# A change to a kernel

A Trainium2 kernel in raw Bass. Each change is traced through the code before it is run; then its result is given, and at the end why.

## The inputs

From the reference program:

~~~python
kernel_name = 'mk_seq_preln_d1_jaxref_r8_f1b352'
~~~

The reference program's inputs, by name, type and shape:

~~~text
L0_attn_x: float32 [8, 512, 128]
L0_attn_g: float32 [1]
L0_attn_uv_w: float32 [640, 128]
L0_attn_gamma: float32 [2, 128]
L0_attn_beta: float32 [2, 128]
L0_attn_w_rel: float32 [255]
L0_attn_o_w: float32 [128, 256]
L0_attn_res_scale: float32 [128]
L0_ffn_gamma: float32 [128]
L0_ffn_beta: float32 [128]
L0_ffn_Wr: float32 [128, 8]
L0_ffn_br: float32 [8]
L0_ffn_W1: float32 [8, 128, 512]
L0_ffn_b1: float32 [8, 512]
L0_ffn_W2: float32 [8, 512, 128]
L0_ffn_b2: float32 [8, 128]
~~~

## The kernel

This version passes the check below. Parts that the changes do not touch are left out, as marked.

~~~python
import concourse.bass as bass
from concourse import mybir
from contextlib import ExitStack
BATCH, L, D, S, E = 8, 512, 128, 128, 256
NE, F, TOPK = 8, 512, 2
P = 128
T = L // P
NT = BATCH * T
ROWS = BATCH * L
REGION = ROWS + P
SLOTS = NE * REGION + P
NSLOT = 16
FIRST, OLD = 5, 6
NA = FIRST * L * TOPK // P - (NE - 1)
NB1 = (OLD * L * TOPK - NA * P + NE * (P - 1)) // P
NBLK = ROWS * TOPK // P + NE - 1
NB = NBLK - NA
# ... lines 18 to 24 stand in the diff
XN_AT, ROUTER_AT, EXP_AT, PREFIX_AT, COUNT_AT = 3, 5, 7, 8, 10
SCATTER_AT, TAILS_AT, ADD_AT, RES_AT = 11, 29, 61, 4
WROW = F + D + T
def build_layer(nc, x, g, uv_w, gamma, beta, w_rel, o_w, res_scale, ffn_gamma, ffn_beta,
                Wr, br, W1, b1, W2, b2, rope_cos, rope_sin, out):
    f32, f32r, u32, i32 = mybir.dt.float32, mybir.dt.float32r, mybir.dt.uint32, mybir.dt.int32
# ... lines 31 to 35 left out
    w_long = nc.dram_tensor("w_long", [1, 3 * P], f32).ap()
    NREL = w_rel.shape[1]
    ctx = ExitStack()
    with ctx:
        def sb(name, shape, dt=f32):
            return ctx.enter_context(nc.sbuf_tensor(name, shape, dt))
        def sem(name):
            return ctx.enter_context(nc.semaphore(name))
        def ps(name, shape):
            return ctx.enter_context(nc.psum_tensor(name, shape, f32))
        B_xT, B_m = ps("B_xT", [P, 512]), ps("B_m", [P, 512])
# ... lines 47 to 52 left out
        ones = sb("ones", [P, P])
        before = sb("before", [P, P])
        minus_half = sb("minus_half", [P, 2 * T])
        iota8 = sb("iota8", [P, NE])
        region8 = sb("region8", [P, NE])
        upto = sb("upto", [P, 2 * NE, 2 * NE])
        eye8 = sb("eye8", [P, NE, NE])
        blk_id = sb("blk_id", [P, NBLK])
        blk128 = sb("blk128", [P, NBLK])
        dest = sb("dest", [P, TOPK, T])
        zrow = sb("zrow", [P, RW])
# ... lines 64 to 68 left out
        w_last = sb("w_last", [P, 1])
        ident_r = sb("ident_r", [P, P], f32r)
        gb = sb("gb", [P, 2, 2])
        g_col = sb("g_col", [P, 1])
        cosT = sb("cosT", [P, L])
        sinT = sb("sinT", [P, L])
        res_rep = sb("res_rep", [P, D])
        fg_col = sb("fg_col", [P, 1])
        fb_col = sb("fb_col", [P, 1])
        br_rep = sb("br_rep", [P, NE])
        wr_sb = sb("wr_sb", [P, NE])
        W1s = sb("W1s", [P, NE, WROW])
        W2s = sb("W2s", [P, NE * F])
        b1_rows = sb("b1_rows", [NE * T, P])
        b1_min = sb("b1_min", [P, NE * T])
        c_rows = sb("c_rows", [2 * NE + 1, D])
        d_b1 = W1s[:, :, F:]
        x_all = sb("x_all", [P, NT, D])
        acc = sb("acc", [P, NT, D])
        own = acc[0:2 * NE + 1, NT - NE:, :]
# ... lines 89 to 95 left out
        rg = sb("rg", [P, T])
        mrg = sb("mrg", [P, T])
# ... lines 98 to 109 left out
        w_row = th_u[0:1, 0:3 * P]
# ... lines 111 to 113 left out
        w_skew = s_rel[:, :, :].rearrange("p k l -> p (k l)")[:, 0:2 * P]
# ... lines 115 to 136 left out
        selcum = sb("selcum", [P, NE], f32r)
        ones_r = sb("ones_r", [P, P], f32r)
        before_r = sb("before_r", [P, P], f32r)
# ... lines 140 to 148 left out
        taken = sb("taken", [P, NE + 1])
# ... lines 150 to 170 left out
        yd = sb("yd", [P, 2, D])
        yb = u2[:, :, :].rearrange("p q l -> p (q l)").rearrange("p (n d) -> p n d", n=NSLOT)
        fin = [x_all[:, b * T * TOPK:(b + 1) * T * TOPK, :].rearrange("p (t k) d -> p t k d", k=TOPK) for b in range(4)]
        fin += [w.rearrange("p k l -> p (k l)").rearrange("p (t k d) -> p t k d", t=T, k=TOPK)
                for w in (gbase[:, :, :], th_v[:, :].rearrange("p (k l) -> p k l", k=2))]
        fin += [v2[:, q, :, :].rearrange("p t (k d) -> p t k d", k=TOPK) for q in range(2)]
# ... lines 177 to 184 stand in the diff
        s_c_ps, s_c_rows, s_d_ps, s_d = sem("c_rows_ps"), sem("c_rows_ready"), sem("d_ps"), sem("d_ready")
        x_loaded = sem("x_loaded")
        ln1_step, ln1_var, ln1_rstd = sem("ln1_step"), sem("ln1_var"), sem("ln1_rstd")
        mr1_ready, rg_ready, xs_ready, z_ready, res_step = sem("mr1_ready"), sem("rg_ready"), sem("xs_ready"), sem("z_ready"), sem("res_step")
        xT_ps, xT_ready, xT_split = sem("xT_ps"), sem("xT_ready"), sem("xT_split")
        proj_ps, silu_done = sem("proj_ps"), sem("silu_done")
        scaled, rope_step = sem("base_scaled"), sem("rope_step")
        s_ps, k_step = sem("scores_ps"), sem("k_step")
        av_ps, gated, ow_ps, x1_ready = sem("av_ps"), sem("gated"), sem("ow_ps"), sem("x1_ready")
        ln2_step, ln2_var, ln2_rstd = sem("ln2_step"), sem("ln2_var"), sem("ln2_rstd")
        sc2_ready, xs2_ready, acc_ready = sem("sc2_ready"), sem("xs2_ready"), sem("acc_ready")
        xn_copied = (sem("xn_copied_even"), sem("xn_copied_odd"))
        xnT_ps, xnT_ready, logit_ps = sem("xnT_ps"), sem("xnT_ready"), sem("logit_ps")
        soft_step, exp_done = sem("softmax_step"), sem("exp_done")
        top_step, prefix_ps, pos_step = sem("top_step"), sem("prefix_ps"), sem("pos_step")
        scattered = (sem("scattered_even"), sem("scattered_odd"))
# ... lines 201 to 208 left out
        y_ps, yd_ready, y_ready = sem("y_ps"), sem("yd_ready"), sem("y_ready")
        fin_loaded = [sem(f"fin_loaded{b}") for b in range(BATCH)]
        half_loaded = [sem(f"half_loaded{h}") for h in range(2)]
        late_loaded = [sem(f"late_loaded{h}") for h in range(2)]
        fin_step, half_step = sem("fin_step"), sem("half_step")
        stored = sem("stored")
        takes_wait = {e.engine: sem(f"takes_wait_{n}") for n, e in
                      enumerate((nc.vector, nc.gpsimd, nc.sync, nc.scalar))}
        block = ctx.enter_context(nc.Block())
        def after(eng, s, value):
            if not isinstance(value, int) or value > 0:
                eng.wait_ge(s, value)
        def tok(b):
            return bass.ds(b * T, T)
        def apart(eng):
            eng.sem_inc(takes_wait[eng.engine], 1)
# ... lines 225 to 231 stand in the diff
        def puts_below(k, end):
            return 16 * len(range(k, end, NSLOT))
        def y2_rows(b):
            return y2[b * L * TOPK:(b + 1) * L * TOPK, :].rearrange("(t p k) d -> p t (k d)", p=P, k=TOPK)
        def out_rows(b):
            return out[b, :, :].rearrange("(t p) d -> p t d", p=P)
        def zero_tails(eng, experts):
            for e in experts:
                row = eng.value_load(tail_pos[0:1, e:e + 1], min_val=0, max_val=SLOTS - 2 * P)
                eng.dma_start(slots[bass.ds(row, P), :], zrow[:, :]).then_inc(tails, 16)
        @block.sync
        def _(sp):
            def load_x(b):
                if b > 0:
                    sp.wait_ge(x_loaded, 16 * b)
                sp.dma_start(x_all[:, b * T:(b + 1) * T, :],
# ... lines 248 to 268 stand in the diff
            sp.dma_start(slots[NE * REGION:SLOTS, :], zrow[:, :]).then_inc(dump_zeroed, 16)
            def copy_rows(b):
                sp.wait_ge(xs2_ready, b + 1)
                after(sp, scattered[b % 2], 16 * TOPK * T * (b // 2))
                sp.dma_start(rows[:, b % 2, 1, :, 0:D], rows[:, b % 2, 0, :, 0:D]).then_inc(xn_copied[b % 2], 16)
            for b in range(BATCH - 1):
                copy_rows(b)
            def load_block(n):
                k = n % NSLOT
                row = sp.value_load(row_tab[0:1, n:n + 1], min_val=0, max_val=SLOTS - P)
                sp.dma_start(xb[:, k, :], slots[bass.ds(row, P), :]).then_inc(blk_loaded[k], 16)
            sp.wait_ge(tabA_step, TABA)
            sp.wait_ge(scattered[0], 16 * TOPK * T * ((FIRST + 1) // 2))
            sp.wait_ge(scattered[1], 16 * TOPK * T * (FIRST // 2))
# ... lines 283 to 305 left out
            for k in range(NSLOT):
                sp.wait_ge(blk_stored[k], puts_below(k, NBLK))
# ... lines 308 to 318 left out
        @block.gpsimd
# ... lines 320 to 356 stand in the diff
                pool.tensor_tensor(rs1[:, :, :], pw1[:, :, :],
                                   minus_half[:, :].rearrange("p (a t) -> p a t", a=2),
                                   ALU.pow).then_inc(ln1_rstd, 1)
            def residual(b, q):
                pool.wait_ge(z_ready, b + 1)
                pool.tensor_tensor(z[:, q % 2], z[:, q % 2], res_rep[:, :].unsqueeze(1).broadcast_to([P, T, D]),
                                   ALU.mult).then_inc(res_step, 1)
                pool.wait_ge(res_step, 2 * b + 1)
                after(pool, x1_ready, b)
                pool.tensor_tensor(res[:, :, :], z[:, q % 2], x_all[:, tok(b), :], ALU.add).then_inc(res_step, 1)
# ... lines 367 to 371 left out
            def scatter_tile(b, q, c):
                if c == 0:
                    pool.wait_ge(pos_step, POS * (b + 1))
                    pool.wait_ge(soft_step, SOFT * (b + 1))
                    pool.wait_ge(xn_copied[b % 2], 16 * (b // 2 + 1))
                pool.indirect_dma_start(
                    out=slots, out_offset=bass.IndirectOffsetOnAxis(ap=pos[:, q % 2, c:c + 1], axis=0),
                    in_=rows[:, q % 2, c // T, c % T, :], in_offset=None).then_inc(scattered[b % 2], 16)
# ... lines 380 to 385 stand in the diff
                if r is not None:
# ... lines 387 to 394 stand in the diff
                    residual(a, q)
# ... lines 396 to 407 left out
            for n in range(NBLK):
                put(n)
                if SCATTER_AT <= n < SCATTER_AT + TOPK * T:
                    scatter_tile(BATCH - 1, BATCH - 1, n - SCATTER_AT)
        @block.scalar
# ... lines 413 to 431 stand in the diff
                after(act, proj_ps, 3 * b - 3)
                nc.scalar.activation(xT[:, q % 2, 0, :], B_xT[:, :], ACT.Copy).then_inc(xT_ready, 1)
            def silu(b, n, q):
# ... lines 435 to 439 left out
                if n == 2:
                    after(act, av_ps, b - 1)
                o, ps = ((base2[:, :], B_xT), (u2[:, q % 2, :], B_uv),
                         (v2[:, q % 2, :, :].rearrange("p t e -> p (t e)"), B_uv))[n]
                nc.scalar.activation(o, ps[:, :], ACT.Silu).then_inc(silu_done, 1)
# ... lines 445 to 467 stand in the diff
                apart(act)
                tile_affine(lambda t: z[:, q % 2, t, :], lambda t: x_all[:, bass.ds(b * T + t, 1), :].rearrange("p a d -> p (a d)"),
                            rs1[:, 0, :], mr1).then_inc(z_ready, 1)
            def squares(b, j):
                act.wait_ge(s_ps, 4 * b + j + 1)
                after(act, k_step, 8 * b + 2 * j - 2)
                after(act, s_ld_last, 0 if b else 16)
                nc.scalar.activation(s_rel[:, j % 2, :], B_S[:, j % 2, :], ACT.Relu, bias=w_last[:, :]).then_inc(k_step, 1)
                if j == 0:
                    after(act, av_ps, b)
# ... lines 478 to 484 stand in the diff
                    nc.scalar.activation(gbase[:, k, :], base2[:, :], ACT.Identity, bias=gb[:, 1, k:k + 1],
                                         scale=gb[:, 0, k:k + 1]).then_inc(scaled, 1)
            def residual_of_ffn(i):
                act.wait_ge(sc2_ready, i // T + 1)
                act.wait_ge(xs2_ready, i // T + 1)
                nc.scalar.activation(acc[:, i, :], acc[:, i, :], ACT.Identity, bias=mr2[:, i:i + 1],
                                     scale=sc2[:, i:i + 1]).then_inc(acc_ready, 1)
            def evac_d(h):
                act.wait_ge(s_d_ps, h + 1)
                nc.scalar.activation(d_b1[:, 4 * h:4 * h + 4, 0:D], B_m[:, :].rearrange("p (e d) -> p e d", d=D),
                                     ACT.Copy).then_inc(s_d, 1)
# ... lines 496 to 505 left out
            def block_input(n):
                act.wait_ge(xbT_ps, n + 1)
                after(act, h_ps, n - 1)
                nc.scalar.activation(xbT[:, n % 2, :], B_T[n % 2], ACT.Identity, bias=fb_col[:, :],
                                     scale=fg_col[:, :]).then_inc(xbT_ready, 1)
            def weighted(n):
# ... lines 512 to 544 stand in the diff
                    silu(n, 0, q)
# ... lines 546 to 548 left out
            for n in range(NBLK + 2):
# ... lines 550 to 561 left out
            for k in range(NSLOT):
                act.wait_ge(blk_stored[k], puts_below(k, NBLK))
# ... lines 564 to 566 left out
            for h in range(2):
                act.wait_ge(half_step, 4 * h + 4)
                act.dma_start(out_rows(OLD + 1)[:, 2 * h:2 * h + 2, :],
# ... lines 570 to 576 stand in the diff
            nc.tensor.transpose(B_uv[:, 4 * P:5 * P], uvw_raw[:, 4, :], ident[:, :])
            for c in range(2):
                last = nc.tensor.transpose(B_uv[:, 640 + c * P:768 + c * P], ow_raw[:, c * P:(c + 1) * P], ident[:, :])
# ... lines 580 to 586 stand in the diff
                    d = 1 - s
                    last = nc.tensor.matmul(B_o[:, s * P:(s + 1) * P], w_skew[:, d * P:(d + 1) * P], flip[:, :],
                                            start=True, stop=True)
# ... lines 590 to 598 stand in the diff
                                                start=(i == 0), stop=(i == NE * T - 1))
                if NE - 1 in experts:
                    last.then_inc(s_c_ps, 1)
# ... lines 602 to 607 stand in the diff
                    last = nc.tensor.matmul(B_m[:, i * D:(i + 1) * D], own[:, 4 * h + i, :], c_rows[:, :],
# ... lines 609 to 617 stand in the diff
                te.wait_ge(xT_split, b + 1)
                for k, (w_part, x_part) in enumerate(PARTS):
                    last = nc.tensor.matmul(B_xT[:, :], uvT[:, w_part, 4 * P:5 * P], xT[:, q % 2, x_part, :],
                                            start=(k == 0), stop=(k == len(PARTS) - 1))
                last.then_inc(proj_ps, 1)
            def project_u(b, q):
                after(te, silu_done, 3 * b)
                for c in range(2):
                    for k, (w_part, x_part) in enumerate(PARTS):
                        last = nc.tensor.matmul(B_uv[:, c * 512:(c + 1) * 512], uvT[:, w_part, c * P:(c + 1) * P],
                                                xT[:, q % 2, x_part, :], start=(k == 0), stop=(k == len(PARTS) - 1))
                last.then_inc(proj_ps, 1)
            def project_v(b, q):
                te.wait_ge(silu_done, 3 * b + 2)
                for t in range(T):
                    for k, (x_part, w_part) in enumerate(PARTS):
                        last = nc.tensor.matmul(B_uv[:, t * E:(t + 1) * E], xT[:, q % 2, x_part, t * P:(t + 1) * P],
                                                uvT[:, w_part, E:2 * E], start=(k == 0), stop=(k == len(PARTS) - 1))
                last.then_inc(proj_ps, 1)
            def scores(b):
# ... lines 638 to 649 left out
            def attend(b, q, tiles):
# ... lines 651 to 660 left out
            def output(b):
                te.wait_ge(gated, b + 1)
                for t in range(T):
                    for c in range(2):
                        last = nc.tensor.matmul(B_o[:, t * P:(t + 1) * P], go[:, c, t * P:(t + 1) * P], owT[:, c, :],
                                                start=(c == 0), stop=(c == 1))
                last.then_inc(ow_ps, 1)
            def transpose_xn(b, q):
                after(te, pos_step, POS * (b - 1) + 1)
                if b == 0:
                    te.wait_ge(s_d, 2)
                te.wait_ge(xs2_ready, b + 1)
                for t in range(T):
                    last = nc.tensor.transpose(B_m[:, t * P:(t + 1) * P], rows[:, q % 2, 0, t, 0:D], ident[:, :])
                last.then_inc(xnT_ps, 1)
            def router(b):
                te.wait_ge(xnT_ready, b + 1)
                for t in range(T):
                    last = nc.tensor.matmul(B_m[:, t * NE:(t + 1) * NE], xnT[:, t * P:(t + 1) * P], wr_sb[:, :],
                                            start=True, stop=True)
                last.then_inc(logit_ps, 1)
            def prefix(b):
# ... lines 683 to 694 left out
            def block_rows(n):
# ... lines 696 to 701 left out
                nc.tensor.transpose(B_T[n % 2], xb[:, n % NSLOT, 0:D], ident[:, :]).then_inc(xbT_ps, 1)
# ... lines 703 to 710 left out
            def expert_out(n):
                w = te.value_load(w_tab[0:1, n:n + 1], min_val=0, max_val=(NE - 1) * F)
                te.wait_ge(h_ready, n + 1)
                after(te, yd_ready, n - 1)
                if n == 0:
                    te.wait_ge(x1_ready, BATCH)
                for c in range(T):
# ... lines 718 to 777 stand in the diff
                if n + 2 < NBLK:
# ... lines 779 to 790 left out
        def _(dve):
            def chain(s, total, b):
                count = [0]
                def link(ins, wait=True):
                    count[0] += 1
                    assert count[0] <= total
                    ins.then_inc(s, 1)
                    if wait:
                        dve.wait_ge(s, total * b + count[0])
# ... lines 800 to 817 stand in the diff
                ts(b1_min[:, :], B_m[:, 0:NE * T], 0.0, None, ALU.min).then_inc(s_b1, 1)
                ts(b1_cols[:, :, NE:NE + 1].rearrange("p i m -> p (i m)"), B_m[:, 0:NE * T], 0.0, None,
# ... lines 820 to 822 left out
                tt(b1_cols[:, :, 0:NE].rearrange("p (e c) m -> p e c m", c=T),
                   b1_min[:, :].rearrange("p (e c) -> p e c", c=T).unsqueeze(3).broadcast_to(ecm),
                   eye8[:, :, :].unsqueeze(2).broadcast_to(ecm), ALU.mult).then_inc(s_b1, 1)
            def bias_window():
                dve.wait_ge(s_wT_ps, 2)
                cp(ident_r[:, :], ident[:, :])
                dve.wait_ge(s_ld_last, 16)
                ts(G[:, 0, :], B_o[:, 0:2 * P], w_last[:, :], None, ALU.subtract).then_inc(s_wT, 1)
                dve.wait_ge(s_wT, 3)
                stt(G[:, 1, :], B_o[:, 0:2 * P], w_last[:, :], G[:, 0, :].bitcast(f32), ALU.subtract,
                    ALU.subtract).then_inc(s_wT, 1)
            def ln1_stats(b):
# ... lines 835 to 843 left out
                ts(pw1[:, 0, :], mv1[:, :, 1], EPS, None, ALU.add)
                link(ts(c1[:, :], mv1[:, :, 1], EPS * EPS, EPS ** 3, ALU.mult, ALU.add))
                tt(pw1[:, 1, :], mv1[:, :, 1], c1[:, :], ALU.max).then_inc(ln1_var, 1)
            def ln1_apply(b):
# ... lines 848 to 854 stand in the diff
            def xT_rest(b, q):
                dve.wait_ge(xT_ready, b + 1)
                tt(xT[:, q % 2, 1, :], B_xT[:, :], xT[:, q % 2, 0, :].bitcast(f32), ALU.subtract).then_inc(xT_split, 1)
            both = [P, 2, L]
            def rope_cos(b):
                dve.wait_ge(s_ld_rope, 48)
                dve.wait_ge(scaled, 2 * b + 2)
                after(dve, rope_step, ROPE * b)
                tt(t1[:, :, :], gbase[:, :, :], cosT[:, :].unsqueeze(1).broadcast_to(both),
                   ALU.mult).then_inc(rope_step, 1)
            def rope_sin(b):
                after(dve, rope_step, ROPE * b)
                dve.wait_ge(scaled, 2 * b + 2)
                for lo, hi in ((0, HALF), (HALF, 0)):
                    tt(t2[lo:lo + HALF, :, :], gbase[hi:hi + HALF, :, :],
                       sinT[hi:hi + HALF, :].unsqueeze(1).broadcast_to([HALF, 2, L]), ALU.mult).then_inc(rope_step, 1)
            def rope_sum(b):
                dve.wait_ge(rope_step, ROPE * b + 3)
                after(dve, s_ps, 4 * b)
                tt(qk[:, :, :], t1[:, :, :], t2[:, :, :], ALU.add).then_inc(rope_step, 1)
            def gate(b, q):
                dve.wait_ge(av_ps, b + 1)
                after(dve, ow_ps, b)
                tt(go[:, :, :], B_o[:, :].rearrange("p (c l) -> p c l", c=2),
                   u2[:, q % 2, :].rearrange("p (c l) -> p c l", c=2), ALU.mult).then_inc(gated, 1)
            def ln2_stats(b):
# ... lines 881 to 896 left out
            def ln2_apply(b, q):
# ... lines 898 to 905 left out
            def logits(b):
# ... lines 907 to 919 left out
            def softmax(b, q, link):
# ... lines 921 to 928 left out
            def top(b):
                link = chain(top_step, TOP, b)
                ktne = [P, TOPK, T, NE]
                link(cp(idf[:, :, :], i8[:, :, 0:TOPK].rearrange("p t k -> p k t")))
                link(tt(pick[:, :, :, :], iota8[:, :].unsqueeze(1).unsqueeze(1).broadcast_to(ktne),
                        idf[:, :, :].unsqueeze(3).broadcast_to(ktne), ALU.is_equal))
                link(tt(sel[:, :, :], pick[:, 0, :, :], pick[:, 1, :, :], ALU.add), wait=False)
# ... lines 936 to 1038 left out
            def hidden_relu(n):
# ... lines 1040 to 1043 left out
                tt(hT[:, n % 2, :].rearrange("p (c r) -> p c r", c=T), B_h[n % 2].rearrange("p (c r) -> p c r", c=T),
                   W1c[n % 4][:, F + D:F + D + T].unsqueeze(2).broadcast_to([P, T, P]), ALU.max).then_inc(h_ready, 1)
            def expert_sum(n):
                dve.wait_ge(y_ps, n + 1)
                after(dve, y_ready, n - 1)
                tt(yd[:, n % 2, :], B_y[n % 2], W1c[n % 4][:, F:F + D], ALU.add).then_inc(yd_ready, 1)
            def add_choice(i):
                b, k = i // TOPK, i % TOPK
                a = acc[:, b * T:(b + 1) * T, :]
                if k == 0:
                    dve.wait_ge(acc_ready, T * (b + 1))
                    dve.wait_ge(fin_loaded[b], 16)
# ... lines 1056 to 1071 stand in the diff
                    next(first_table)
                    next(rest)
                    next(first_table)
                    last_residual(q)
                    next(rest)
                if p is not None:
# ... lines 1078 to 1115 stand in the diff
                if 2 <= n:
                    expert_sum(n - 2)
                if 0 < n < NBLK:
# ... lines 1119 to 1167 left out
~~~

## The check

Each version is built for the chip and then run in the instruction-level simulator with its race detector on. The run must end, and the outputs must be finite and agree with the reference within bounds. A version can fail by a data race, a semaphore race, a deadlock, NaN or inf, wrong values, a read of memory that it has not written, or a refusal by the build. The simulator fills memory that was never written with NaN and refuses most reads of bytes that still belong to an earlier tile.

## Change 1, to the kernel above

~~~diff
--- before.py
+++ after.py
@@ -18,7 +18,7 @@
 RW = D + 2
 NOWHERE = ROWS * TOPK + 808
 EPS = 1e-5
-POOL0, ROPE, SOFT, TOP, POS = 22, 4, 10, 3, 6
+POOL_A, POOL0, ROPE, SOFT, TOP, POS = 9, 22, 4, 10, 3, 6
 TABA, TAIL_AT, TABB = 16, 2, 21
 HALF = S // 2
 PARTS = ((0, 0), (0, 1), (1, 0))
@@ -177,8 +177,8 @@
         s_dve0, s_act0 = sem("setup_dve_step"), sem("table_loaded")
         s_ld_uvw, s_ld_b1, s_ld_small, s_ld_skew = sem("uvw_loaded"), sem("b1_loaded"), sem("small_loaded"), sem("skew_loaded")
         s_w_row, s_ld_rope, s_ld_rep, s_ld_w1 = sem("bias_row_filled"), sem("rope_loaded"), sem("rep_loaded"), sem("w1_loaded")
-        s_ld_w2, s_ld_b2 = sem("w2_loaded"), sem("b2_loaded")
-        s_ld_affine, s_ld_last = sem("ffn_affine_loaded"), sem("last_bias_loaded")
+        s_ld_w2, s_ld_b2 = (sem("w2_low_loaded"), sem("w2_high_loaded")), sem("b2_loaded")
+        s_ld_g, s_ld_affine, s_ld_last = sem("g_loaded"), sem("ffn_affine_loaded"), sem("last_bias_loaded")
         s_pool0 = sem("pool_constants")
         s_wT_ps, s_wT = sem("weights_transposed_psum"), sem("weights_transposed")
         s_b1_ps, s_b1 = sem("b1T_ps"), sem("b1T_step")
@@ -225,7 +225,7 @@
         def pipeline(eng):
             def at(t):
                 return [b if 0 <= b < BATCH else None for b in (t + 2, t + 1, t, t - 1)] + [t]
-            for t in range(-2, BATCH):
+            for t in range(1, BATCH):
                 yield at(t)
         def loads_of(n):
             return 16 * (n // NSLOT + 1)
@@ -248,21 +248,32 @@
                              x[b, :, :].rearrange("(t p) d -> p t d", p=P)).then_inc(x_loaded, 16)
             load_x(0)
             sp.dma_start(uvw_raw[:, :, :], uv_w.rearrange("(c p) d -> p c d", p=P)).then_inc(s_ld_uvw, 16)
-            sp.dma_start(b1_rows[:, :], b1.rearrange("e (c p) -> (e c) p", p=P)).then_inc(s_ld_b1, 16)
-            load_x(1)
-            sp.wait_ge(s_w_row, 1)
-            sp.dma_start(w_long, w_row[:, :]).then_inc(s_ld_skew, 16)
-            sp.dma_start(cosT[:, :], rope_cos).then_inc(s_ld_rope, 16)
-            for lo, hi in ((0, HALF), (HALF, 0)):
-                sp.dma_start(sinT[lo:lo + HALF, :], rope_sin[hi:hi + HALF, :]).then_inc(s_ld_rope, 16)
-            sp.wait_ge(s_ld_skew, 32)
-            sp.dma_start(w_skew[:, :], bass.AP(tensor=w_long.tensor, offset=0,
-                                               ap=[[1, P], [1, 2 * P]])).then_inc(s_ld_skew, 16)
-            for rep, vector in ((res_rep, res_scale), (br_rep, br)):
-                sp.dma_start(rep[:, :], vector.partition_broadcast(P)).then_inc(s_ld_rep, 16)
-            load_x(2)
+            with nc.allow_non_contiguous_dma(reason="512 words, once"):
+                sp.dma_start(g_col[:, :], g.partition_broadcast(P)).then_inc(s_ld_g, 16)
+                sp.dma_start(b1_rows[:, :], b1.rearrange("e (c p) -> (e c) p", p=P)).then_inc(s_ld_b1, 16)
+                load_x(1)
+                for k, w in enumerate((gamma, beta)):
+                    sp.dma_start(gb[:, k, :], w.rearrange("k s -> s k")).then_inc(s_ld_small, 16)
+                sp.dma_start(cosT[:, :], rope_cos).then_inc(s_ld_rope, 16)
+                sp.wait_ge(s_w_row, 1)
+                sp.dma_start(w_long, w_row[:, :]).then_inc(s_ld_skew, 16)
+                for lo, hi in ((0, HALF), (HALF, 0)):
+                    sp.dma_start(sinT[lo:lo + HALF, :], rope_sin[hi:hi + HALF, :]).then_inc(s_ld_rope, 16)
+                sp.dma_start(w_last[:, :], w_rel[0, NREL - 1:NREL].partition_broadcast(P)).then_inc(s_ld_last, 16)
+                sp.wait_ge(s_ld_skew, 32)
+                sp.dma_start(w_skew[:, :], bass.AP(tensor=w_long.tensor, offset=0,
+                                                   ap=[[1, P], [1, 2 * P]])).then_inc(s_ld_skew, 16)
+                for rep, vector in ((res_rep, res_scale), (br_rep, br)):
+                    sp.dma_start(rep[:, :], vector.partition_broadcast(P)).then_inc(s_ld_rep, 16)
+                load_x(2)
+                sp.dma_start(wr_sb[:, :], Wr).then_inc(s_ld_affine, 16)
+                sp.dma_start(fg_col[:, :], ffn_gamma.rearrange("(d a) -> d a", a=1)).then_inc(s_ld_affine, 16)
+                sp.dma_start(fb_col[:, :], ffn_beta.rearrange("(d a) -> d a", a=1)).then_inc(s_ld_affine, 16)
+            sp.dma_start(c_rows[NE + 1:2 * NE + 1, :], b2).then_inc(s_ld_b2, 16)
             sp.dma_start(W1s[:, :, 0:F],
                          W1.rearrange("e h f -> h e f")).then_inc(s_ld_w1, 16)
+            for b in range(3, BATCH):
+                load_x(b)
             for b in range(3, BATCH):
                 load_x(b)
             sp.wait_ge(s_pool0, POOL0)
@@ -320,37 +331,39 @@
         def _(pool):
             pool.memset(ones[:, :], 1.0).then_inc(s_pool0, 1)
             pool.memset(ident[:, :], 0.0).then_inc(s_pool0, 1)
+            pool.memset(eye8[:, :, :], 0.0).then_inc(s_pool0, 1)
             pool.memset(flip[:, :], 0.0).then_inc(s_pool0, 1)
             pool.memset(minus_half[:, :], -0.5).then_inc(s_pool0, 1)
-            pool.memset(upto[:, :, :], 1.0).then_inc(s_pool0, 1)
-            pool.memset(zrow[:, :], 0.0).then_inc(s_pool0, 1)
-            pool.memset(eye8[:, :, :], 0.0).then_inc(s_pool0, 1)
-            pool.memset(own[:, :, :], 0.0).then_inc(s_pool0, 1)
-            pool.memset(taken[:, 0:1], 0.0).then_inc(s_pool0, 1)
-            pool.iota(iota8[:, :], [[1, NE]], 0, 0, allow_small_or_imprecise_dtypes=True).then_inc(s_pool0, 1)
-            pool.iota(region8[:, :], [[REGION, NE]], 0, 0, allow_small_or_imprecise_dtypes=True).then_inc(s_pool0, 1)
-            pool.iota(blk_id[:, :], [[1, NBLK]], 0, 0, allow_small_or_imprecise_dtypes=True).then_inc(s_pool0, 1)
-            pool.iota(blk128[:, :], [[P, NBLK]], 0, 0, allow_small_or_imprecise_dtypes=True).then_inc(s_pool0, 1)
-            pool.iota(dest[:, :, :], [[1, TOPK], [TOPK * P, T]], 0, TOPK,
-                      allow_small_or_imprecise_dtypes=True).then_inc(s_pool0, 1)
-            pool.wait_ge(s_pool0, 14)
+            pool.wait_ge(s_pool0, 5)
             pool.affine_select(out=ident[:, :], in_=ident[:, :], compare_op=ALU.not_equal, fill=1.0,
                                base=0, pattern=[[-1, P]], channel_multiplier=1).then_inc(s_pool0, 1)
+            pool.affine_select(out=before[:, :], in_=ones[:, :], compare_op=ALU.is_gt, fill=0.0,
+                               base=0, pattern=[[1, P]], channel_multiplier=-1).then_inc(s_pool0, 1)
+            pool.affine_select(out=eye8[:, :, :], in_=eye8[:, :, :], compare_op=ALU.not_equal, fill=1.0,
+                               base=0, pattern=[[1, NE], [-1, NE]], channel_multiplier=0).then_inc(s_pool0, 1)
             pool.affine_select(out=flip[:, :], in_=flip[:, :], compare_op=ALU.not_equal, fill=1.0,
                                base=1 - P, pattern=[[1, P]], channel_multiplier=1).then_inc(s_pool0, 1)
-            pool.affine_select(out=before[:, :], in_=ones[:, :], compare_op=ALU.is_gt, fill=0.0,
-                               base=0, pattern=[[1, P]], channel_multiplier=-1).then_inc(s_pool0, 1)
-            pool.affine_select(out=upto[:, :, :], in_=upto[:, :, :], compare_op=ALU.is_ge, fill=0.0,
-                               base=0, pattern=[[1, 2 * NE], [-1, 2 * NE]], channel_multiplier=0).then_inc(s_pool0, 1)
-            pool.affine_select(out=eye8[:, :, :], in_=eye8[:, :, :], compare_op=ALU.not_equal, fill=1.0,
-                               base=0, pattern=[[1, NE], [-1, NE]], channel_multiplier=0).then_inc(s_pool0, 1)
-            pool.affine_select(out=own[:, :, :], in_=own[:, :, :], compare_op=ALU.not_equal, fill=1.0,
-                               base=0, pattern=[[-1, NE], [0, P]], channel_multiplier=1).then_inc(s_pool0, 1)
-            pool.wait_ge(s_pool0, 20)
-            pool.affine_select(out=own[:, :, :], in_=own[:, :, :], compare_op=ALU.is_gt, fill=1.0,
-                               base=NE, pattern=[[0, NE], [0, P]], channel_multiplier=-1).then_inc(s_pool0, 1)
-            pool.memset(zrow[:, D:D + 1].bitcast(u32), NOWHERE).then_inc(s_pool0, 1)
-            pool.wait_ge(s_pool0, POOL0)
+            def later_constants():
+                pool.memset(upto[:, :, :], 1.0).then_inc(s_pool0, 1)
+                pool.memset(zrow[:, :], 0.0).then_inc(s_pool0, 1)
+                pool.memset(own[:, :, :], 0.0).then_inc(s_pool0, 1)
+                pool.memset(taken[:, 0:1], 0.0).then_inc(s_pool0, 1)
+                pool.iota(iota8[:, :], [[1, NE]], 0, 0, allow_small_or_imprecise_dtypes=True).then_inc(s_pool0, 1)
+                pool.iota(region8[:, :], [[REGION, NE]], 0, 0, allow_small_or_imprecise_dtypes=True).then_inc(s_pool0, 1)
+                pool.iota(blk_id[:, :], [[1, NBLK]], 0, 0, allow_small_or_imprecise_dtypes=True).then_inc(s_pool0, 1)
+                pool.iota(blk128[:, :], [[P, NBLK]], 0, 0, allow_small_or_imprecise_dtypes=True).then_inc(s_pool0, 1)
+                pool.iota(dest[:, :, :], [[1, TOPK], [TOPK * P, T]], 0, TOPK,
+                          allow_small_or_imprecise_dtypes=True).then_inc(s_pool0, 1)
+                pool.wait_ge(s_pool0, POOL_A + 9)
+                pool.affine_select(out=upto[:, :, :], in_=upto[:, :, :], compare_op=ALU.is_ge, fill=0.0,
+                                   base=0, pattern=[[1, 2 * NE], [-1, 2 * NE]], channel_multiplier=0).then_inc(s_pool0, 1)
+                pool.affine_select(out=own[:, :, :], in_=own[:, :, :], compare_op=ALU.not_equal, fill=1.0,
+                                   base=0, pattern=[[-1, NE], [0, P]], channel_multiplier=1).then_inc(s_pool0, 1)
+                pool.wait_ge(s_pool0, POOL_A + 11)
+                pool.affine_select(out=own[:, :, :], in_=own[:, :, :], compare_op=ALU.is_gt, fill=1.0,
+                                   base=NE, pattern=[[0, NE], [0, P]], channel_multiplier=-1).then_inc(s_pool0, 1)
+                pool.memset(zrow[:, D:D + 1].bitcast(u32), NOWHERE).then_inc(s_pool0, 1)
+                pool.wait_ge(s_pool0, POOL0)
             def ln1_pow(b):
                 pool.wait_ge(ln1_var, b + 1)
                 after(pool, z_ready, b)
@@ -380,6 +393,12 @@
             def scatter(b, q):
                 for c in range(TOPK * T):
                     scatter_tile(b, q, c)
+            ln1_pow(0)
+            later_constants()
+            ln1_pow(1)
+            pool.wait_ge(s_ld_rep, 16 * 2)
+            ln1_pow(2)
+            residual(0, 0)
             for n, p, a, r, q in pipeline(pool):
                 if a is not None and n is not None:
                     residual(a, q)
@@ -387,8 +406,6 @@
                     ln2_pow(r)
                 if n is not None:
                     ln1_pow(n)
-                if n is not None and p is None:
-                    pool.wait_ge(s_ld_rep, 16 * 2)
                 if r is not None and r > 0 and n is not None:
                     scatter(r - 1, q)
                 if a == BATCH - 2:
@@ -413,19 +430,10 @@
         def _(act):
             act.dma_start(w_row[:, 0:NREL], w_rel).then_inc(s_ld_skew, 16)
             act.dma_start(ow_raw[:, :], o_w).then_inc(s_ld_uvw, 16)
-            with nc.allow_non_contiguous_dma(reason="one word for all partitions, once"):
-                act.dma_start(w_last[:, :], w_rel[0, NREL - 1:NREL].partition_broadcast(P)).then_inc(s_ld_last, 16)
-            with nc.allow_non_contiguous_dma(reason="512 words, once"):
-                for n, w in enumerate((gamma, beta)):
-                    act.dma_start(gb[:, n, :], w.rearrange("k s -> s k")).then_inc(s_ld_small, 16)
-                act.dma_start(g_col[:, :], g.partition_broadcast(P)).then_inc(s_ld_small, 16)
-                act.dma_start(wr_sb[:, :], Wr).then_inc(s_ld_small, 16)
-                act.dma_start(fg_col[:, :], ffn_gamma.rearrange("(d a) -> d a", a=1)).then_inc(s_ld_affine, 16)
-                act.dma_start(fb_col[:, :], ffn_beta.rearrange("(d a) -> d a", a=1)).then_inc(s_ld_affine, 16)
-            act.dma_start(c_rows[NE + 1:2 * NE + 1, :], b2).then_inc(s_ld_b2, 16)
-            act.dma_start(W2s[:, :].rearrange("p (e c d) -> p e c d", e=NE, c=T),
-                          W2.rearrange("e (c p) d -> p e c d", p=P)).then_inc(s_ld_w2, 16)
-            act.wait_ge(s_pool0, POOL0)
+            for h in range(2):
+                act.dma_start(W2s[:, h * 4 * F:(h + 1) * 4 * F].rearrange("p (e c d) -> p e c d", e=4, c=T),
+                              W2[4 * h:4 * h + 4].rearrange("e (c p) d -> p e c d", p=P)).then_inc(s_ld_w2[h], 16)
+            act.wait_ge(s_pool0, 1)
             nc.scalar.activation(xnT[:, 0:1], ones[:, 0:1], ACT.Silu).then_inc(s_act0, 1)
             def evac_xT(b, q):
                 act.wait_ge(xT_ps, b + 1)
@@ -445,23 +453,25 @@
             def evac_xnT(b):
                 act.wait_ge(xnT_ps, b + 1)
                 after(act, logit_ps, b)
-                after(act, s_ld_affine, 0 if b else 32)
+                after(act, s_ld_affine, 0 if b else 48)
                 nc.scalar.activation(xnT[:, :], B_m[:, :], ACT.Identity, bias=fb_col[:, :],
                                      scale=fg_col[:, :]).then_inc(xnT_ready, 1)
             def exps(b):
                 act.wait_ge(soft_step, SOFT * b + 3)
                 nc.scalar.activation(th[:, :, :], lm[:, :, :], ACT.Tanh, scale=0.5).then_inc(exp_done, 1)
-            def tile_affine(outs, ins, scale, bias):
+            def tile_affine(outs, ins, scale, bias, each=None):
                 for t in range(T):
                     last = nc.scalar.activation(outs(t), ins(t), ACT.Identity, bias=bias[:, t:t + 1],
                                                 scale=scale[:, t:t + 1])
+                    if each is not None and t < T - 1:
+                        last.then_inc(each, 1)
                 return last
             def scaled_x(b):
                 act.wait_ge(rg_ready, 2 * b + 2)
                 after(act, xT_ps, b)
                 apart(act)
                 tile_affine(lambda t: xs[:, t, :], lambda t: x_all[:, bass.ds(b * T + t, 1), :].rearrange("p a d -> p (a d)"),
-                            rg, mrg).then_inc(xs_ready, 1)
+                            rg, mrg, xs_ready).then_inc(xs_ready, 1)
             def first_norm(b, q):
                 act.wait_ge(mr1_ready, b + 1)
                 after(act, res_step, 2 * b - 2)
@@ -478,7 +488,7 @@
                 act.wait_ge(k_step, 8 * b + 2 * j + 1)
                 nc.scalar.activation(K[:, j, :], s_rel[:, j % 2, :], ACT.Square).then_inc(k_step, 1)
             def scale_base(b):
-                after(act, s_ld_small, 0 if b else 16 * 4)
+                after(act, s_ld_small, 0 if b else 32)
                 act.wait_ge(silu_done, 3 * b + 1)
                 after(act, rope_step, ROPE * b - 1)
                 for k in range(2):
@@ -512,33 +522,47 @@
                 act.wait_ge(yd_ready, n + 1)
                 nc.scalar.activation(yb[:, n % NSLOT, :], yd[:, n % 2, :], ACT.Copy,
                                      scale=xb[:, n % NSLOT, D + 1:D + 2]).then_inc(y_ready, 1)
+            scaled_x(0)
+            evac_xT(0, 0)
+            first_norm(0, 0)
+            silu(0, 0, 0)
+            scale_base(0)
+            silu(0, 1, 0)
+            scaled_x(1)
+            first_norm(1, 1)
+            evac_xT(1, 1)
+            silu(0, 2, 0)
+            squares(0, 0)
+            squares(0, 1)
+            silu(1, 0, 1)
+            squares(0, 2)
+            squares(0, 3)
+            scale_base(1)
+            silu(1, 1, 1)
+            scaled_x(2)
+            first_norm(2, 2)
+            evac_d(0)
+            evac_xT(2, 2)
+            evac_d(1)
+            silu(1, 2, 1)
+            silu(2, 0, 2)
             for n, p, a, r, q in pipeline(act):
                 if p is not None:
                     scale_base(p)
-                if a is not None:
-                    for j in range(T):
-                        squares(a, j)
-                if p is not None and a is None:
-                    act.wait_ge(s_ld_skew, 32)
+                for j in range(T):
+                    squares(a, j)
                 if p is not None:
                     silu(p, 1, q + 1)
-                if a == 0:
-                    evac_d(0)
-                    evac_d(1)
                 if n is not None:
                     scaled_x(n)
-                if r is not None:
-                    evac_xnT(r)
-                if n is not None and a is not None:
+                evac_xnT(r)
+                if n is not None:
                     first_norm(n, q)
                 if a == BATCH - 1:
                     weights_of(0)
                 if n is not None:
                     evac_xT(n, q)
-                if r is not None:
-                    exps(r)
-                if n is not None and a is None:
-                    first_norm(n, q)
+                exps(r)
                 if p is not None:
                     silu(p, 2, q + 1)
                 if n is not None:
@@ -570,7 +594,7 @@
                               acc[:, (OLD + 1) * T + 2 * h:(OLD + 1) * T + 2 * h + 2, :]).then_inc(stored, 16)
         @block.tensor
         def _(te):
-            te.wait_ge(s_pool0, POOL0)
+            te.wait_ge(s_pool0, POOL_A)
             te.wait_ge(s_ld_uvw, 32)
             for c in range(4):
                 last = nc.tensor.transpose(B_uv[:, c * P:(c + 1) * P], uvw_raw[:, c, :], ident[:, :])
@@ -580,7 +604,6 @@
             last.then_inc(s_wT_ps, 1)
             te.wait_ge(s_ld_b1, 16)
             nc.tensor.transpose(B_m[:, 0:NE * T], b1_rows[:, :], ident[0:NE * T, 0:NE * T]).then_inc(s_b1_ps, 1)
-            te.wait_ge(s_wT, 2)
             def bias_window():
                 te.wait_ge(s_ld_skew, 48)
                 for s in range(2):
@@ -590,9 +613,10 @@
                 last.then_inc(s_wT_ps, 1)
             def constant_rows(experts):
                 if 0 in experts:
-                    te.wait_ge(s_ld_w2, 16)
                     te.wait_ge(s_b1, 4)
                 for e in experts:
+                    if e % 4 == 0:
+                        te.wait_ge(s_ld_w2[e // 4], 16)
                     for c in range(T):
                         i = e * T + c
                         last = nc.tensor.matmul(B_m[0:NE + 1, P:2 * P], b1_cols[:, i, :], W2s[:, i * D:(i + 1) * D],
@@ -602,6 +626,7 @@
             def constants_of(h):
                 if h == 0:
                     te.wait_ge(s_c_rows, 1)
+                    te.wait_ge(s_pool0, POOL0)
                     te.wait_ge(s_ld_b2, 16)
                 after(te, s_d, h)
                 for i in range(4):
@@ -609,9 +634,9 @@
                                             start=True, stop=True)
                 last.then_inc(s_d_ps, 1)
             def transpose_x(b):
-                te.wait_ge(xs_ready, b + 1)
                 after(te, silu_done, 3 * b - 2)
                 for t in range(T):
+                    te.wait_ge(xs_ready, T * b + t + 1)
                     last = nc.tensor.transpose(B_xT[:, t * P:(t + 1) * P], xs[:, t, :], ident[:, :])
                 last.then_inc(xT_ps, 1)
             def project_base(b, q):
@@ -718,60 +743,62 @@
                     last = nc.tensor.matmul(B_y[n % 2], hT[:, n % 2, c * P:(c + 1) * P],
                                             W2s[:, bass.ds(w + c * D, D)], start=(c == 0), stop=(c == T - 1))
                 last.then_inc(y_ps, 1)
+            transpose_x(0)
+            constant_rows((0,))
+            te.wait_ge(s_wT, 2)
+            project_base(0, 0)
+            project_u(0, 0)
+            bias_window()
+            constant_rows((1, 2))
+            project_v(0, 0)
+            transpose_x(1)
+            constant_rows((3, 4))
+            te.wait_ge(s_wT, 4)
+            scores(0)
+            project_base(1, 1)
+            project_u(1, 1)
+            constant_rows((5, 6, 7))
+            attend(0, 0, (0, 1))
+            constants_of(0)
+            transpose_x(2)
+            attend(0, 0, (2,))
+            constants_of(1)
+            attend(0, 0, (3,))
+            project_v(1, 1)
+            project_base(2, 2)
+            output(0)
             for n, p, a, r, q in pipeline(te):
-                if a == 0:
-                    te.wait_ge(s_wT, 4)
-                if a is not None:
-                    scores(a)
+                scores(a)
                 if p is not None:
                     project_u(p, q + 1)
-                if a == 0:
-                    constants_of(0)
-                if p is not None and a is None:
-                    bias_window()
-                if a is not None:
-                    attend(a, q, (0,))
+                attend(a, q, (0,))
                 if a == BATCH - 2:
                     count(0, FIRST)
                 if a == BATCH - 1:
                     count(1, OLD)
-                if a is not None:
-                    attend(a, q, (1,))
-                if a == 0:
-                    constants_of(1)
+                attend(a, q, (1,))
                 if a == BATCH - 2:
                     te.wait_ge(tabA_step, 1)
                 if a == BATCH - 1:
                     te.wait_ge(seg_known, 1)
-                if r is not None:
-                    transpose_xn(r, q + 1)
-                if a is not None:
-                    attend(a, q, (2,))
-                if r is not None:
-                    router(r)
-                if p is not None and a is None:
-                    project_v(p, q + 1)
-                    constant_rows(range(0, NE // 2))
+                transpose_xn(r, q + 1)
+                attend(a, q, (2,))
+                router(r)
                 if n is not None:
                     transpose_x(n)
-                if p is not None and a is None:
-                    constant_rows(range(NE // 2, NE))
-                if a is not None:
-                    attend(a, q, (3,))
-                if p is not None and a is not None:
+                attend(a, q, (3,))
+                if p is not None:
                     project_v(p, q + 1)
                 if n is not None:
                     project_base(n, q)
-                if r is not None and n is not None or a == BATCH - 2:
+                if a < BATCH - 1:
                     prefix(r)
-                if a == BATCH - 1:
+                else:
                     block_rows(0)
                     block_rows(1)
                     hidden(0)
-                if a is not None:
-                    output(a)
-                if a == BATCH - 1:
-                    prefix(r)
+                output(a)
+            prefix(BATCH - 2)
             for n in range(NBLK + 1):
                 if 0 < n < NBLK:
                     hidden(n)
@@ -800,18 +827,22 @@
                 return link
             tt, ts, stt = nc.vector.tensor_tensor, nc.vector.tensor_scalar, nc.vector.scalar_tensor_tensor
             cp, red = nc.vector.tensor_copy, nc.vector.tensor_reduce
-            dve.wait_ge(s_pool0, POOL0)
-            cp(ones_r[:, :], ones[:, :])
-            cp(before_r[:, :], before[:, :])
-            ts(selcum[:, :], ones[:, 0:NE], 0.0, None, ALU.mult).then_inc(s_dve0, 1)
-            dve.wait_ge(s_ld_skew, 16)
-            cp(w_row[:, NREL:], w_row[:, NREL - 1:NREL].broadcast_to([1, 3 * P - NREL])).then_inc(s_w_row, 1)
-            def weights():
+            def scan_constants():
+                dve.wait_ge(s_pool0, POOL_A)
+                cp(ones_r[:, :], ones[:, :])
+                cp(before_r[:, :], before[:, :])
+                ts(selcum[:, :], ones[:, 0:NE], 0.0, None, ALU.mult).then_inc(s_dve0, 1)
+            def bias_row():
+                dve.wait_ge(s_ld_skew, 16)
+                cp(w_row[:, NREL:], w_row[:, NREL - 1:NREL].broadcast_to([1, 3 * P - NREL])).then_inc(s_w_row, 1)
+            def weights_high():
                 dve.wait_ge(s_wT_ps, 1)
                 cp(uvT[:, 0, :], B_uv[:, 0:640]).then_inc(s_wT, 1)
+            def weights_low():
                 dve.wait_ge(s_wT, 1)
                 tt(uvT[:, 1, :], B_uv[:, 0:640], uvT[:, 0, :].bitcast(f32), ALU.subtract)
                 cp(owT[:, :, :], B_uv[:, 640:896].rearrange("p (c d) -> p c d", c=2)).then_inc(s_wT, 1)
+            def expert_bias():
                 dve.wait_ge(s_b1_ps, 1)
                 ts(d_b1[:, :, D:D + T], B_m[:, 0:NE * T].rearrange("p (e c) -> p e c", e=NE), -1.0, None,
                    ALU.mult).then_inc(s_b1, 1)
@@ -848,7 +879,7 @@
                 dve.wait_ge(ln1_rstd, b + 1)
                 after(dve, z_ready, b)
                 stt(mr1[:, :], mv1[:, :, 0], -1.0, rs1[:, 0, :], ALU.mult, ALU.mult).then_inc(mr1_ready, 1)
-                after(dve, xs_ready, b)
+                after(dve, xs_ready, T * b)
                 ts(rg[:, :], rs1[:, 1, :], g_col[:, :], None, ALU.mult).then_inc(rg_ready, 1)
                 dve.wait_ge(rg_ready, 2 * b + 1)
                 stt(mrg[:, :], mv1[:, :, 0], -1.0, rg[:, :], ALU.mult, ALU.mult).then_inc(rg_ready, 1)
@@ -1056,16 +1087,40 @@
                 else:
                     dve.wait_ge(fin_step, i)
                 tt(a, a, fin[b][:, :, k, :], ALU.add).then_inc(fin_step, 1)
+            ln1_stats(0)
+            bias_row()
+            scan_constants()
+            weights_high()
+            dve.wait_ge(s_ld_g, 16)
+            ln1_apply(0)
+            weights_low()
+            expert_bias()
+            xT_rest(0, 0)
+            ln1_stats(1)
+            rope_cos(0)
+            ln1_apply(1)
+            rope_sin(0)
+            bias_window()
+            rope_sum(0)
+            xT_rest(1, 1)
+            ln1_stats(2)
+            rope_cos(1)
+            ln1_apply(2)
+            rope_sin(1)
+            rope_sum(1)
+            dve.wait_ge(s_c_ps, 1)
+            cp(c_rows[0:NE + 1, :], B_m[0:NE + 1, P:2 * P]).then_inc(s_c_rows, 1)
+            xT_rest(2, 2)
+            gate(0, 0)
+            ln2_stats(0)
             dve.wait_ge(s_dve0, 1)
             dve.wait_ge(s_pool0, POOL0)
+            dve.wait_ge(s_ld_rep, 16 * 2)
             first_table, rest = table_a(), segments()
             for n, p, a, r, q in pipeline(dve):
                 if n is not None:
                     ln1_stats(n)
-                if n is not None and p is None:
-                    dve.wait_ge(s_ld_small, 16 * 4)
-                if r is not None:
-                    ln2_apply(r, q + 1)
+                ln2_apply(r, q + 1)
                 if a == BATCH - 2:
                     next(first_table)
                 if a == BATCH - 1:
@@ -1078,38 +1133,24 @@
                     rope_cos(p)
                 if n is not None:
                     ln1_apply(n)
-                if n is not None and p is None:
-                    weights()
                 if p is not None:
                     rope_sin(p)
-                if p is not None and a is None:
-                    bias_window()
-                if r == 0:
-                    dve.wait_ge(s_ld_rep, 16 * 2)
-                if p is not None:
                     rope_sum(p)
-                if r is not None:
-                    link = logits(r)
+                link = logits(r)
                 if n is not None:
                     xT_rest(n, q)
-                if p is not None and a is None:
-                    dve.wait_ge(s_c_ps, 1)
-                    cp(c_rows[0:NE + 1, :], B_m[0:NE + 1, P:2 * P]).then_inc(s_c_rows, 1)
                 if a == BATCH - 1:
                     gate(a, q)
-                if r is not None:
-                    top(r)
+                top(r)
                 if a == BATCH - 1:
                     hidden_relu(0)
-                if a is not None and a < BATCH - 1:
+                if a < BATCH - 1:
                     gate(a, q)
-                if r is not None:
-                    softmax(r, q + 1, link)
-                if r is not None and a < BATCH - 1:
+                softmax(r, q + 1, link)
+                if a < BATCH - 1:
                     positions(r, q + 1)
-                if a is not None:
-                    ln2_stats(a)
-                if r is not None and a == BATCH - 1:
+                ln2_stats(a)
+                if a == BATCH - 1:
                     positions(r, q + 1)
             table = table_b()
             for n in range(NBLK + 2):
~~~

### Trace

1. The hunks, in order.
 - Constants: `POOL_A = 9` is added.
 - Semaphores: `s_ld_w2` becomes a pair and `s_ld_g` is new.
 - `pipeline` now starts at t=1.
 - SP: small loads move here from ACT, and a loop `for b in range(3, BATCH): load_x(b)` is added above the existing one.
 - Pool: constants are split at 9, with a written-out prologue.
 - ACT: W2 arrives in two halves; `xs_ready` counts per tile; `s_ld_affine` goes to 48 and `s_ld_small` to 32; a prologue is added; the `s_ld_skew` 32 wait is removed.
 - PE: per-tile waits in `transpose_x`, split `constant_rows`, and a prologue.
 - DVE: setup is split into functions, with a prologue.

2. Pool counts. Five memsets give 5, then four selects give 9 = POOL_A. `later_constants` adds nine (18 = POOL_A+9), two selects (20 = POOL_A+11), then a select and a memset (22 = POOL0). The group A selects read `ident`, `ones`, `eye8` and `flip`, all written before `wait_ge(s_pool0, 5)`. PE's first reads need `ident` and `flip`, covered by POOL_A. `own` is read in `constants_of`, after `te.wait_ge(s_pool0, POOL0)`. ACT's dummy Silu reads only `ones`, the first memset. Could value 1 come from a later memset? The five are on one queue, and the Trainium skill describes GpSimd's queue as strict FIFO, although its cores may drift inside an instruction; the completion increment fires only after all eight cores finish. This closes.

3. Small loads. `s_ld_small` gets gamma and beta: 32, as waited. `s_ld_affine` gets Wr, fg and fb: 48, as waited in `evac_xnT`; `router` reads `wr_sb` after `xnT_ready`. `s_ld_g` reaches 16 before `ln1_apply(0)`. `s_ld_rope` is 48 by three loads. `s_ld_skew` is 16 (ACT), 32 (w_long), 48 (w_skew), each step gated. These totals agree.

4. `xs_ready`. Tiles 0 to 2 pass `each`, and the last is incremented by the caller: 4 per batch. `transpose_x(b)` waits 4b+1 to 4b+4; DVE waits `T*b` before rewriting `rg`. The counts fit.

5. Deadlock question over the prologues.
 - PE: `transpose_x(0)` needs `scaled_x(0)`, which needs `ln1_apply(0)`, which needs `ln1_pow(0)`; DVE reaches it after `weights_high`, whose `s_wT_ps` 1 PE gives first.
 - `constant_rows((0,))` needs `s_b1` 4, produced in `expert_bias`, before any DVE wait on PE's later work.
 - `xT_rest(0)` needs `evac_xT(0)`. `ln1_apply(1)` follows `rope_cos(0)`, which needs `scale_base(0)`, ahead of `scaled_x(1)` on ACT.
 - DVE's `bias_window` needs `s_wT_ps` 2, which PE gives after `project_u(0)`.
 - `evac_d(0)` needs `constants_of(0)`, behind `constant_rows((5, 6, 7))` and `attend(0, 0, (0, 1))`; those need squares 0 and 1 of batch 0, earlier on ACT, and DVE's `c_rows` copy, which only needs `s_c_ps`.
 - `transpose_x(2)` needs `silu_done` 4; ACT issues `silu(1, 0, 1)` before it.
 No cycle appears.

6. PSUM. `constant_rows` accumulates in `B_m[0:9, 128:256]` from i=0 to 31 across other calls. Those calls write `B_xT`, `B_uv`, `B_o` and, as far as printed, the score bank, so no other `start=True` lands in `B_m` meanwhile. `expert_bias` finishes its printed `B_m` reads under `s_b1` 4. The skew window sits in `s_rel`; `squares(0, 0)` follows `scores(0)`, which follows `s_wT` 4, hence the window's matmuls. The removed `s_ld_skew` 32 wait may have guarded `w_row` in `th_u`; writers of `th_u` lie in lines left out, so this stays unsettled and carries no weight.

7. The doubled load loop. After the change SP issues load_x(0), (1), (2), then 3..7, then 3..7 again. Each call does `sp.wait_ge(x_loaded, 16 * b)` and a DMA into `x_all[:, b * T:(b + 1) * T, :]` with `.then_inc(x_loaded, 16)`. First pass: load 3 waits 48, load 4 waits 64, ..., load 7 waits 112 and would bring the total to 128. Second pass: load 3 again waits 48, already passed, so it is issued with the first load 7 in flight. Loads 4, 5, 6 and 7 wait 64, 80, 96 and 112, all below or at what SP has already seen, so all five go out at once. The total ends at 208 instead of 128.

8. Does anything order the second writes? For b=7, the first load's completion is the increment to 128, and the second load of 7 waits only 112. Two DMAs therefore write `x_all[:, 28:32, :]` with no wait between them. The Trainium skill's DMA page says descriptors on one engine and queue may start in order while an earlier write is still unfinished, and that only the full completion semaphore gives order. The writes are unordered, even though the data is the same.

9. Readers. `scaled_x` and `first_norm` read `x_all` for batches 3 to 7, and Pool's `residual` for batches 3 to 6. The printed `load_x` rewrites those bytes a second time, and no printed reader waits for a value above 128; the `ln1_stats` wait is in lines left out, but a per-batch count of 16(b+1) would pass on the first load. Later, `fin[0..3]` reuses `x_all[:, 0:32, :]`, which the second loads also touch. Same values do not matter to a race detector.

10. Semaphore side. With the first load 7 and the second load 3 both in flight, 128 can be reached by a mixture of increments, as the skill warns for DMAs sharing one semaphore. That is a semaphore hazard too, but the wait it would spoil, for batch 7, comes late in the DVE stream. The write pair of step 8 is early.

11. Forecast. Setup counts and the prologue order hold up. The repeated `load_x` loop leaves overlapping DMA writes and reads of `x_all` that no wait separates, on every schedule. The data race should be met first, ahead of the `x_loaded` ambiguity; values would probably be the same bytes, so wrong results are less likely.

Verdict before the run: it fails with a data race (chance of passing: 6 in 100).

### Result

The version failed with a data race.

~~~text
RaceCondition: Single-core race (core 0)
WRITE(x_all) without proper synchronization with prior op WRITE(x_all) that updates x_loaded to 128, but this WRITE only waited on x_loaded >= 112. Both are SDMA packets (numbered per (queue, engine) ring, over the whole run, in the order their producers registered them): prior is packets on HWDGE queue of SP (qSPDynamicHW) engines 0,1,2,3,4,5,6,7,8,9,10,11,12,13,14,15 (#25 on engine 0); current is packets on HWDGE queue of SP (qSPDynamicHW) engines 0,1,2,3,4,5,6,7,8,9,10,11,12,13,14,15 (#30 on engine 0): same ring (engine 0), but no packet from #25 up to (not including) #30 carries DMB or WB, [cut]
Prior Instruction I-86 :  SP DMACopy wait:S[x_loaded]>=112 out=[dt.float32@x_all_set+3584:[[4096, 128], [128, 4], [1, 128]]] in=[dt.float32@L0_attn_x_set+458752:[[128, 128], [16384, 4], [1, 128]]] queue=qSPDynamicHW mode=Copy oob_is_err=True cce_op=AluOpType.bypass single_packet=False ant_dge_precooked=True  update:S[x_loaded]+=16
Current Instruction I-96 :  SP DMACopy wait:S[x_loaded]>=112 out=[dt.float32@x_all_set+3584:[[4096, 128], [128, 4], [1, 128]]] in=[dt.float32@L0_attn_x_set+458752:[[128, 128], [16384, 4], [1, 128]]] queue=qSPDynamicHW mode=Copy oob_is_err=True cce_op=AluOpType.bypass single_packet=False ant_dge_precooked=True  update:S[x_loaded]+=16
~~~

## Trying a fix

Steps 7 and 8 found it. I-86 and I-96 are the first and second load_x(7): both write x_all from element 3584 (28 tiles of 128), and both wait only for x_loaded >= 112, while I-86's completion is 128. The added loop over range(3, BATCH) set it off.

~~~diff
--- before.py
+++ after.py
@@ -273,6 +273,4 @@
             sp.dma_start(W1s[:, :, 0:F],
                          W1.rearrange("e h f -> h e f")).then_inc(s_ld_w1, 16)
-            for b in range(3, BATCH):
-                load_x(b)
             for b in range(3, BATCH):
                 load_x(b)
~~~

With one loop left, each batch is loaded once, load_x(b) waits for 16 * b and x_loaded ends at 128, so the repeated writes and the mixed increments go. No other count moves. The risk is a fault that the early stop hid: the prologues' order, or the dropped s_ld_skew wait for w_row, which rests on left-out users of th_u. Steps 2 to 5 found the printed counts sound, so a pass is likely. Chance of passing: 90 in 100.

The patched version passed the check.

The run confirms that one pass over batches 3 to 7 clears the race report, with the prologues, moved loads and split counts kept; the patched version was not run on a chip. The patch cures the fault: each slice of `x_all` is loaded once, and no order is added. It gives up only the repeated loads. The dropped `s_ld_skew` wait was not tested alone, so the pass does not say what guards `w_row` in the left-out lines.

## Why change 1 failed

The Trainium skill's DMA page gives the rule: one ring does not order a write after an earlier write, and only the full completion count shows that the earlier data has landed. Before the change no such wait was needed between two loads of one batch, since each batch was loaded once.

On a chip the write pair itself carries identical bytes. The extra increments, however, could fill 128 before load 7 has fully landed; the reader's wait is left out, so harm there is likely but not shown (not run).

The trace in hindsight. Steps 7 and 8 decided it. Step 5 is false where it says that the `c_rows` copy "only needs `s_c_ps`": in DVE's program it also stands behind the waits of `rope_cos(1)`, `ln1_apply(2)` and `rope_sum(1)`. No cycle follows from that, as the patched version keeps these prologues and ends. Step 9 on the `ln1_stats` wait, and step 6 on `th_u` and the score bank, rest on left-out lines. Step 10's mixed count is real arithmetic, though unreported; the patched version lacks it, with eight loads ending at 128. Its pass also shows that the doubts in steps 2 to 6 bring no failure in the simulator.

To carry over. When loads are moved or repeated in a queue, replay every wait against the running semaphore total: a second DMA into the same bytes is safe against the first one's write once ordered after the first one's full completion value, by its own queue's wait or through another engine that waited for it; the value that the first one waited on is not enough, and the readers of those bytes must be ordered with the second DMA too.
